# Attention phase of a fused Flamingo block: load queue for x, evacuation of one query quadrant, and placement of the next block's layer-norm steps and the softmax-free denominators

A Trainium2 kernel in Tile, reviewed for correctness before it was run.

## The reference

~~~python
import numpy as np
import jax
import jax.numpy as jnp
def _softmax(x, axis=-1):
    return jax.nn.softmax(x, axis=axis)
def _gelu(x):
    return jax.nn.gelu(x, approximate=True)
def _silu(x):
    return jax.nn.silu(x)
def _sigmoid(x):
    return jax.nn.sigmoid(x)
def _layernorm(x, axis=-1, eps=1e-05):
    m = jnp.mean(x, axis=axis, keepdims=True)
    v = jnp.var(x, axis=axis, keepdims=True)
    return (x - m) / jnp.sqrt(v + eps)
def _scatter_add(tgt, idx, src, axis=0):
    return tgt.at[idx].add(src)
def _segment_sum(src, seg, n):
    return jax.ops.segment_sum(src, seg, n)
kernel_name = 'mk_flamingo_gated_d2_seqx_r4_57d6a2'
def setup_inputs(seed: int=0):
    np.random.seed(seed)
    _w = jnp.asarray
    def _rec_inputs():
        import jax
        import jax.numpy as jnp
        _rk = jax.random.key(seed)
        x = -0.000125 + 0.9999 * jax.random.normal(jax.random.fold_in(_rk, 1), (8, 512, 512), jnp.float32)
        _lenS = 512 - jax.random.randint(jax.random.fold_in(_rk, 7), (8,), 0, max(1, 512 // 4) + 1, jnp.int32)
        _lenS2 = 64 - jax.random.randint(jax.random.fold_in(_rk, 8), (8,), 0, max(1, 64 // 4) + 1, jnp.int32)
        _ctx_2048P = jax.random.normal(jax.random.fold_in(_rk, 11), (8, 16, 512), jnp.float32)
        _ctx_2048c = jax.random.dirichlet(jax.random.fold_in(_rk, 511), 0.3 * jnp.ones((16,), jnp.float32), (8, 64))
        _ctx_2048t = jnp.einsum('bsk,bkd->bsd', _ctx_2048c, _ctx_2048P)
        _ctx_2048t = _ctx_2048t * jax.lax.rsqrt(jnp.mean(jnp.square(_ctx_2048t)) + 1e-12) * 0.953939
        ctx_2048 = -1.52775e-05 + 0.999936 * (_ctx_2048t + 0.3 * jax.random.normal(jax.random.fold_in(_rk, 611), (8, 64, 512), jnp.float32))
        _validS = jnp.arange(512)[None, :] < _lenS[:, None]
        _validS2 = jnp.arange(64)[None, :] < _lenS2[:, None]
        _causal = jnp.tril(jnp.ones((512, 512), dtype=bool))
        mask_BxS2_bk0 = jnp.logical_not(jnp.broadcast_to(_validS2[:, :], (8, 64)))
        _g = jax.random.normal(jax.random.fold_in(_rk, 9001), (2, 2), jnp.float32)
        _g = jnp.sign(_g) * jnp.maximum(jnp.abs(_g), 1.0) + (_g == 0) * 1.0
        g_xattn = _g[0]
        g_ffn = _g[1]
        return (x, ctx_2048, mask_BxS2_bk0, g_xattn, g_ffn)
    x, ctx_2048, mask_BxS2_bk0, g_xattn, g_ffn = _rec_inputs()
    def _L0_xattn_setup():
        import jax, jax.numpy as jnp
        import numpy as np
        EPS = 1e-06
        NUM_HEADS = 16
        def _feature_map(x):
            return jnp.where(x > 0, x + 1.0, jnp.exp(x))
        key = jax.random.key(seed)
        ks = jax.random.split(key, 7)
        B, L, S, D = (4, 1024, 1024, 512)
        sc = 1.0 / np.sqrt(D)
        return {'query': jax.random.normal(ks[0], (B, L, D), jnp.float32), 'kv': jax.random.normal(ks[1], (B, S, D), jnp.float32), 'Wq': jax.random.normal(ks[2], (D, D), jnp.float32) * sc, 'Wg': jax.random.normal(ks[3], (D, D), jnp.float32) * sc, 'bg': jnp.ones((D,), jnp.float32), 'Wkv': jax.random.normal(ks[4], (2 * D, D), jnp.float32) * sc, 'Wo': jax.random.normal(ks[5], (D, D), jnp.float32) * sc}
    _L0_xattn_all = _L0_xattn_setup()
    _L0_xattn_in = {k: v for k, v in _L0_xattn_all.items() if k in ('Wq', 'Wg', 'bg', 'Wkv', 'Wo')}
    del _L0_xattn_all
    def _L0_ffn_setup():
        import jax, jax.numpy as jnp
        import numpy as np
        L, N, E, H, K = (512, 8, 512, 2048, 8)
        key = jax.random.key(seed)
        ks = jax.random.split(key, 6)
        return {'x': jax.random.normal(ks[0], (L, N, E), dtype=jnp.float32), 'proj1': jax.random.normal(ks[1], (H, E), dtype=jnp.float32) * 0.02, 'proj1_bias': jax.random.normal(ks[2], (H,), dtype=jnp.float32) * 0.02, 'proj2': jax.random.normal(ks[3], (E, H), dtype=jnp.float32) * 0.02, 'proj2_bias': jax.random.normal(ks[4], (E,), dtype=jnp.float32) * 0.02, 'gate_w': jax.random.normal(ks[5], (E, K), dtype=jnp.float32)}
    _L0_ffn_all = _L0_ffn_setup()
    _L0_ffn_in = {k: v for k, v in _L0_ffn_all.items() if k in ('proj1', 'proj1_bias', 'proj2', 'proj2_bias', 'gate_w')}
    del _L0_ffn_all
    def _L1_xattn_setup():
        import jax, jax.numpy as jnp
        import numpy as np
        key = jax.random.key(seed)
        k1, k2, k3 = jax.random.split(key, 3)
        B, S, D, M = (8, 512, 512, 128)
        hidden_states = jax.random.normal(k1, (B, S, D), dtype=jnp.float32)
        memory_tokens = jax.random.normal(k2, (B, M, D), dtype=jnp.float32)
        memory_mask = jax.random.randint(k3, (B, M), 0, 2).astype(jnp.bool_)
        return {'hidden_states': hidden_states, 'memory_tokens': memory_tokens, 'memory_mask': memory_mask}
    _L1_xattn_all = _L1_xattn_setup()
    _L1_xattn_in = {k: v for k, v in _L1_xattn_all.items() if k in ()}
    del _L1_xattn_all
    def _L1_ffn_setup():
        import jax, jax.numpy as jnp
        import numpy as np
        TOP_K = 8
        NUM_GROUPS = 8
        key = jax.random.key(seed)
        ks = jax.random.split(key, 6)
        T_B, T_S, H, I, E, G = (1, 512, 512, 192, 32, NUM_GROUPS)
        hidden_states = jax.random.normal(ks[0], (T_B, T_S, H), dtype=jnp.float32)
        gate_weight = jax.random.normal(ks[1], (E, H), dtype=jnp.float32) * 0.02
        gate_up_proj = jax.random.normal(ks[2], (E, 2 * I, H), dtype=jnp.float32) * 0.02
        down_proj = jax.random.normal(ks[3], (E, H, I), dtype=jnp.float32) * 0.02
        merge_groups = jax.random.randint(ks[4], (E,), 0, G, dtype=jnp.int64)
        merge_groups = merge_groups.at[:G].set(jnp.arange(G, dtype=jnp.int64))
        dominant_experts = jax.random.randint(ks[5], (G,), 0, E, dtype=jnp.int64)
        return {'hidden_states': hidden_states, 'gate_weight': gate_weight, 'gate_up_proj': gate_up_proj, 'down_proj': down_proj, 'merge_groups': merge_groups, 'dominant_experts': dominant_experts}
    _L1_ffn_all = _L1_ffn_setup()
    _L1_ffn_in = {k: v for k, v in _L1_ffn_all.items() if k in ('gate_weight', 'gate_up_proj', 'down_proj', 'merge_groups', 'dominant_experts')}
    del _L1_ffn_all
    return {'x': x, 'ctx_2048': ctx_2048, 'mask_BxS2_bk0': mask_BxS2_bk0, 'g_xattn': g_xattn, 'g_ffn': g_ffn, 'L0_xattn_Wq': _L0_xattn_in['Wq'], 'L0_xattn_Wg': _L0_xattn_in['Wg'], 'L0_xattn_bg': _L0_xattn_in['bg'], 'L0_xattn_Wkv': _L0_xattn_in['Wkv'], 'L0_xattn_Wo': _L0_xattn_in['Wo'], 'L0_ffn_proj1': _L0_ffn_in['proj1'], 'L0_ffn_proj1_bias': _L0_ffn_in['proj1_bias'], 'L0_ffn_proj2': _L0_ffn_in['proj2'], 'L0_ffn_proj2_bias': _L0_ffn_in['proj2_bias'], 'L0_ffn_gate_w': _L0_ffn_in['gate_w'], 'L1_ffn_gate_weight': _L1_ffn_in['gate_weight'], 'L1_ffn_gate_up_proj': _L1_ffn_in['gate_up_proj'], 'L1_ffn_down_proj': _L1_ffn_in['down_proj'], 'L1_ffn_merge_groups': _L1_ffn_in['merge_groups'], 'L1_ffn_dominant_experts': _L1_ffn_in['dominant_experts']}
def reference(x, ctx_2048, mask_BxS2_bk0, g_xattn, g_ffn, L0_xattn_Wq, L0_xattn_Wg, L0_xattn_bg, L0_xattn_Wkv, L0_xattn_Wo, L0_ffn_proj1, L0_ffn_proj1_bias, L0_ffn_proj2, L0_ffn_proj2_bias, L0_ffn_gate_w, L1_ffn_gate_weight, L1_ffn_gate_up_proj, L1_ffn_down_proj, L1_ffn_merge_groups, L1_ffn_dominant_experts):
    import jax
    import jax.numpy as jnp
    def _L0_xattn_ref(query, kv, Wq, Wg, bg, Wkv, Wo):
        import jax, jax.numpy as jnp
        import numpy as np
        EPS = 1e-06
        NUM_HEADS = 16
        def _feature_map(x):
            return jnp.where(x > 0, x + 1.0, jnp.exp(x))
        B, L, D = query.shape
        S = kv.shape[1]
        H = NUM_HEADS
        hd = D // H
        q = query @ Wq.T
        gate = jax.nn.sigmoid(query @ Wg.T + bg)
        kvp = kv @ Wkv.T
        k, v = jnp.split(kvp, 2, axis=-1)
        q = _feature_map(q.reshape(B, L, H, hd).transpose(0, 2, 1, 3))
        k = _feature_map(k.reshape(B, S, H, hd).transpose(0, 2, 1, 3))
        v = v.reshape(B, S, H, hd).transpose(0, 2, 1, 3)
        kv_summary = jnp.einsum('bhsd,bhse->bhde', k, v)
        k_sum = k.sum(axis=-2)
        z = 1.0 / (jnp.einsum('bhld,bhd->bhl', q, k_sum)[..., None] + EPS)
        attn = jnp.einsum('bhld,bhde->bhle', q, kv_summary) * z
        attn = attn.transpose(0, 2, 1, 3).reshape(B, L, D)
        out = attn * gate @ Wo.T
        return out
    def _L0_ffn_ref(x, proj1, proj1_bias, proj2, proj2_bias, gate_w):
        import jax, jax.numpy as jnp
        import numpy as np
        L, N, E, H, K = (512, 8, 512, 2048, 8)
        dst = jnp.argmax(jnp.einsum('lne,ek->lnk', x, gate_w), axis=-1)
        h = jax.nn.gelu(jnp.einsum('lne,he->lnh', x, proj1) + proj1_bias, approximate=False)
        out = jnp.einsum('lnh,eh->lne', h, proj2) + proj2_bias
        del dst
        return out
    def _L1_xattn_ref(hidden_states, memory_tokens, memory_mask):
        import jax, jax.numpy as jnp
        import numpy as np
        B, S, D = hidden_states.shape
        scale = 1.0 / jnp.sqrt(jnp.asarray(D, hidden_states.dtype))
        scores = jnp.einsum('bsd,bmd->bsm', hidden_states, memory_tokens) * scale
        neg_inf = jnp.asarray(-1e+30, scores.dtype)
        scores = jnp.where(memory_mask[:, None, :], scores, neg_inf)
        attn = jax.nn.softmax(scores, axis=-1)
        readout = jnp.einsum('bsm,bmd->bsd', attn, memory_tokens)
        valid_b = jnp.any(memory_mask, axis=-1)
        out = jnp.where(valid_b[:, None, None], readout, jnp.zeros_like(readout))
        return out
    def _L1_ffn_ref(hidden_states, gate_weight, gate_up_proj, down_proj, merge_groups, dominant_experts):
        import jax, jax.numpy as jnp
        import numpy as np
        TOP_K = 8
        NUM_GROUPS = 8
        B, S, H = hidden_states.shape
        G = dominant_experts.shape[0]
        x = hidden_states.reshape(-1, H)
        logits = jnp.einsum('th,eh->te', x, gate_weight)
        probs = jax.nn.softmax(logits.astype(jnp.float32), axis=-1).astype(logits.dtype)
        top_val, top_idx = jax.lax.top_k(probs, TOP_K)
        top_val = top_val / jnp.sum(top_val, axis=-1, keepdims=True)
        sel_group = merge_groups[top_idx]
        onehot = jax.nn.one_hot(sel_group, G, dtype=top_val.dtype)
        w_tg = jnp.einsum('tk,tkg->tg', top_val, onehot)
        gu = gate_up_proj[dominant_experts]
        dn = down_proj[dominant_experts]
        h = jnp.einsum('th,goh->tgo', x, gu)
        gate, up = jnp.split(h, 2, axis=-1)
        act = jax.nn.silu(gate) * up
        y = jnp.einsum('tgi,ghi->tgh', act, dn)
        out = jnp.einsum('tg,tgh->th', w_tg, y)
        return out.reshape(B, S, H)
    x = x + jnp.tanh(g_xattn[0]) * _L0_xattn_ref(_layernorm(x, axis=-1), ctx_2048, L0_xattn_Wq, L0_xattn_Wg, L0_xattn_bg, L0_xattn_Wkv, L0_xattn_Wo)
    x = x + jnp.tanh(g_ffn[0]) * _L0_ffn_ref(_layernorm(x, axis=-1), L0_ffn_proj1, L0_ffn_proj1_bias, L0_ffn_proj2, L0_ffn_proj2_bias, L0_ffn_gate_w)
    x = x + jnp.tanh(g_xattn[1]) * _L1_xattn_ref(_layernorm(x, axis=-1), ctx_2048, mask_BxS2_bk0)
    x = x + jnp.tanh(g_ffn[1]) * _L1_ffn_ref(_layernorm(x, axis=-1), L1_ffn_gate_weight, L1_ffn_gate_up_proj, L1_ffn_down_proj, L1_ffn_merge_groups, L1_ffn_dominant_experts)
    return x
_drawn_inputs = setup_inputs
def setup_inputs(seed=0):
    import zlib
    import numpy as np
    out = dict(_drawn_inputs(seed))
    spreads = {'g_ffn': (-1.0, 0.6), 'L0_xattn_bg': (1.0, 0.6)}
    factors = {'L0_xattn_Wq': 7.965,
     'L0_ffn_proj1_bias': 8.0,
     'L0_ffn_proj2_bias': 4.607,
     'L1_ffn_gate_weight': 8.0,
     'L1_ffn_gate_up_proj': 5.568,
     'L1_ffn_down_proj': 5.603}
    for name, (base, spread) in spreads.items():
        noise = np.random.default_rng([zlib.crc32(name.encode()), seed]).standard_normal(out[name].shape)
        drawn = base * np.exp(spread * noise) if base else spread * noise
        out[name] = jnp.asarray(drawn.astype(out[name].dtype))
    for name, factor in factors.items():
        out[name] = (out[name] * factor).astype(out[name].dtype)
    return out
~~~

## The kernel before

This version passed the check below.

Parts that the change does not touch are left out, as marked.

~~~python
import math
from contextlib import ExitStack
from types import SimpleNamespace
import concourse.bass as bass
import concourse.tile as tile
from concourse import mybir
from concourse._compat import with_exitstack
from concourse.bass import ds, ts
from concourse.masks import make_identity
F32 = mybir.dt.float32
I32 = mybir.dt.int32
U8 = mybir.dt.uint8
BF16 = mybir.dt.bfloat16
AF = mybir.ActivationFunctionType
ALU = mybir.AluOpType
AX = mybir.AxisListType
PSUM = bass.MemoryType.PSUM
P = 128
B, S, D = 8, 512, 512
M = 64
NT = S // P
NC = D // P
HD = 32
DFF = 2048
NF = DFF // P
E, G, I = 32, 8, 192
NJ = G * I // P
LN_EPS = 1e-5
ATT_EPS = 1e-6
NEG = 1e30
H2 = 256
class Ordered:
    def __init__(self, tc, name, on):
        self._tc, self._engine, self._name, self._on = tc, getattr(tc.nc, name), name, on
    def __getattr__(self, name):
        f = getattr(self._engine, name)
        if self._name not in self._on:
            return f
        def call(*args, **kw):
# ... lines 40 to 68 left out
):
    in_order = {"tensor", "vector", "scalar", "gpsimd", "sync"}
    nc = SimpleNamespace(**{e: Ordered(tc, e, in_order) for e in in_order})
    stack = ctx.enter_context
    const = stack(tc.tile_pool(name="const", bufs=1))
    work = stack(tc.tile_pool(name="work", bufs=2))
    small = stack(tc.tile_pool(name="small", bufs=2))
    dram = stack(tc.tile_pool(name="dram", bufs=1, space=bass.MemoryType.DRAM))
    phase = ExitStack()
    awork = phase.enter_context(tc.tile_pool(name="attention", bufs=1))
    first = ExitStack()
    start = first.enter_context(tc.tile_pool(name="start", bufs=1))
    ps = phase.enter_context(tc.tile_pool(name="ps", bufs=4, space=PSUM))
    kvp = first.enter_context(tc.tile_pool(name="kvp", bufs=2, space=PSUM))
    bank = {"ps": ps}
    def psum(name):
        return bank["ps"].tile([P, 512], F32, tag="ps", name=name)
    def acc_bank(name):
        return bank["acc"].tile([P, 2, H2], F32, tag="acc", name=name)
    def temp(name):
        return work.tile([P, 512], F32, tag="t2", name=name, bufs=8)
    def halves(t):
        return t.rearrange("p (n t) -> p n t", t=H2)
    RING = 16
    def ring(name):
        return work.tile([P, 2, H2], F32, tag="ring", name=name, bufs=RING)
    xs = {}
    between = {
        (ph, b): dram.tile([P, NT, D], F32, tag=f"x_{ph}_{b}", name=f"x_{ph}_{b}")
        for ph in ("ff0", "ff1")
        for b in range(B)
    }
    def load_x(ph, b):
        if ph == "xa0" and b % 4 == 3:
            t = awork.tile([P, NT, D], F32, tag="x4", name=f"x_{ph}{b}")
        else:
            t = work.tile([P, NT, D], F32, tag="x", name=f"x_{ph}{b}", bufs=3)
        if ph == "xa0":
            src = x[ts(b, S), :].rearrange("(t p) d -> p t d", p=P)
        else:
            src = between[ph, b]
        nc.sync.dma_start(out=t, in_=src)
        xs[ph, b] = t
    stores = []
    def flush():
        while stores:
            store_x(*stores.pop(0))
    def store_x(ph, b):
        t = xs.pop((ph, b))
        if ph == "ff1":
            for i in range(NT):
                nc.sync.dma_start(out=out[ds(b * S + i * P, P), :], in_=t[:, i, :])
        else:
            nc.scalar.dma_start(out=between[{"xa0": "ff0", "ff0": "ff1"}[ph], b], in_=t)
    ctx_pairs = [start.tile([P, D], F32, tag=f"ctx{n}", name=f"ctx2_{n}") for n in range(B // 2)]
    w_kv = {}
    def load_ctx(pair):
        nc.sync.dma_start(out=ctx_pairs[pair], in_=ctx_in[ts(pair, P), :])
    def load_kv(what, at):
        for c in range(NC):
            t = ring(f"w_{what}{c}").rearrange("p n f -> p (n f)")
            nc.sync.dma_start(out=t, in_=wkv[ts(c, P), at : at + D])
            w_kv[what, c] = t
    load_ctx(0)
    load_ctx(1)
    load_kv("k", 0)
    load_kv("v", D)
    load_x("xa0", 0)
    load_ctx(2)
    load_ctx(3)
    zeros = start.tile([P, P], F32, tag="zeros", name="zeros")
    nc.vector.memset(zeros, 0.0)
    idle = psum("idle")
    for _ in range(6):
        nc.tensor.matmul(idle[:, 0:P], lhsT=zeros, rhs=zeros, start=True, stop=True)
    ident = const.tile([P, P], F32, tag="ident", name="ident")
    make_identity(tc.nc, ident)
    heads = awork.tile([P, HD], F32, tag="heads", name="heads")
# ... lines 147 to 149 left out
    neg_half = const.tile([P, NT], F32, tag="neg_half", name="neg_half")
    nc.vector.memset(neg_half, -0.5)
    bg_sb = const.tile([P, NC], F32, tag="bg", name="bg_sb")
    for c in range(NC):
        nc.gpsimd.dma_start(out=bg_sb[ts(c, HD), :], in_=bg.rearrange("(h e) c -> c e h", e=HD)[c])
    gates_in = const.tile([P, 4], F32, tag="gates_in", name="gates_in")
    nc.gpsimd.dma_start(out=gates_in[:, 0:2], in_=g_xattn.partition_broadcast(P))
    nc.gpsimd.dma_start(out=gates_in[:, 2:4], in_=g_ffn.partition_broadcast(P))
    bg_half = const.tile([P, NC], F32, tag="bgh", name="bg_half")
    gates = const.tile([P, 4], F32, tag="gates", name="gates")
    gates_half = const.tile([P, 4], F32, tag="gates_half", name="gates_half")
    gate_xa0, gate_xa1, gate_ff0 = gates_half[:, 0:1], gates[:, 1:2], gates[:, 2:3]
    gate_ff1 = gates_half[:, 3:4]
    GATE = {"xa0": gate_xa0, "ff0": gate_ff0, "ff1": gate_ff1}
# ... lines 164 to 177 left out
    def combine(eng, w):
        for _ in combining(eng, w):
            pass
    def open_attention(name):
        t = awork.tile([P, 7, 2, H2], F32, tag=name, name=name)
        return [t[:, k] for k in range(7)]
    w_q, w_g, w_o = (open_attention(n) for n in ("w_q", "w_g", "w_o"))
    for half in range(2):
        for j in range(2):
            rows = wq.rearrange("(c p) f -> p c f", p=P)
            nc.sync.dma_start(out=w_q[2 * half + j], in_=rows[:, ts(half, 2), ts(j, H2)])
    raw_g = []
    for c in range(NC):
        raw_g.append(ring(f"raw_g{c}").rearrange("p n f -> p (n f)"))
        nc.sync.dma_start(out=raw_g[c], in_=wg[ts(c, P), :])
    rows = wo.rearrange("(c h e) f -> c h e f", c=NC, h=NC)
    for j in range(2):
        for h in range(NC):
            nc.sync.dma_start(out=w_o[2 * (h // 2) + j][:, h % 2, :], in_=rows[:, h, :, ts(j, H2)])
    load_x("xa0", 1)
    def order_gate():
        for c in range(NC):
            t = raw_g[c].rearrange("p (c h e) -> p h c e", c=NC, h=NC)
            for j in range(2):
                dst = w_g[2 * (c // 2) + j][:, c % 2, :].rearrange("p (h c e) -> p h c e", h=2, c=NC)
                nc.scalar.copy(dst, t[:, ts(j, 2)])
        combine(nc.gpsimd, w_g)
        combine(nc.gpsimd, w_o)
    store = {
        (ph, kind, i, q): dram.tile([P, 2, H2], F32, tag=f"{ph}_{kind}{i}_{q}", name=f"{ph}_{kind}{i}_{q}")
        for ph, kind, n in (("ff0", "up", 4), ("ff0", "down", 4), ("ff1", "up", 6), ("ff1", "down", 3))
        for i in range(n)
        for q in range(7)
    }
    picked = []
    def pick_experts():
        for g in range(G):
            picked.append(nc.sync.value_load(de_sb[0:1, g : g + 1], min_val=0, max_val=E - 1))
    def pieces(lo, hi, cut):
        at = lo
# ... lines 218 to 221 left out
    def raw_p1(t, i):
        src = p1.rearrange("(c p) f -> p c f", p=P)
        for half in range(2):
            for j in range(2):
                nc.sync.dma_start(
                    out=t[2 * half + j],
                    in_=src[:, ts(half, 2), DFF // 2 * j + H2 * i : DFF // 2 * j + H2 * (i + 1)],
                )
    def raw_p2(t, i):
        src = p2.rearrange("(c p) f -> p c f", p=P)
        for half in range(2):
            for j in range(2):
                c = NF // 2 * half + 2 * i
                nc.sync.dma_start(out=t[2 * half + j], in_=src[:, c : c + 2, ts(j, H2)])
    def raw_gu(t, i):
        for g, lo, hi in pieces(H2 * i, H2 * (i + 1), H2):
            for j in range(2):
                at = j * I + lo - g * I
                for half in range(2):
                    nc.sync.dma_start(
                        out=t[2 * half + j][:, :, lo - H2 * i : hi - H2 * i],
                        in_=gu[ds(picked[g], 1), ts(half, H2), at : at + hi - lo].rearrange(
# ... lines 244 to 246 left out
    def raw_dn(t, i):
        for g, lo, hi in pieces(512 * i, 512 * (i + 1), P):
            c = lo // P - 4 * i
            for j in range(2):
                nc.sync.dma_start(
                    out=t[2 * (c // 2) + j][lo % P : (hi - 1) % P + 1, c % 2, :],
                    in_=dn[ds(picked[g], 1), lo - g * I : hi - g * I, ts(j, H2)].rearrange(
# ... lines 254 to 256 left out
    def build_weights(ph, tile7):
        todo = {
            "ff0": (("up", raw_p1, 4), ("down", raw_p2, 4)),
            "ff1": (("up", raw_gu, 6), ("down", raw_dn, 3)),
        }[ph]
        todo = [(kind, raw, i) for kind, raw, n in todo for i in range(n)]
        def load(kind, raw, i):
            t = tile7(f"{ph}_{kind}{i}")
            raw(t, i)
            return t
        t = load(*todo[0])
        yield
        for n, (kind, raw, i) in enumerate(todo):
            following = load(*todo[n + 1]) if n + 1 < len(todo) else None
            yield from combining(nc.gpsimd, t)
            for q in range(7):
                nc.sync.dma_start(out=store[ph, kind, i, q], in_=t[q])
            yield
            t = following
    def normed(ph, b, tag):
        xb = xs[ph, b]
        xnT = work.tile([P, NC, S], F32, tag="xnT", name=f"xnT_{tag}")
        mv = small.tile([P, NT, 2], F32, tag="mv", name=f"mv_{tag}")
        if ph == "xa0":
            in_order.add("vector")
        for t in range(NT):
            st = small.tile([P, 6], F32, tag="st", name=f"st_{tag}_{t}")
            nc.vector.bn_stats(st, xb[:, t, :])
            nc.vector.bn_aggr(mv[:, t, :], st)
        if b:
            in_order.discard("vector")
        var = small.tile([P, NT], F32, tag="var", name=f"var_{tag}")
        nc.vector.tensor_scalar(var, mv[:, :, 1], LN_EPS, None, ALU.add)
        rstd = small.tile([P, NT], F32, tag="rstd", name=f"rstd_{tag}")
        nc.gpsimd.tensor_tensor(rstd, var, neg_half, ALU.pow)
        if ph == "xa0" or tag.startswith("ff1"):
            yield
        xn = {}
        def norm(t):
            xn[t] = work.tile([P, D], F32, tag="xn", name=f"xn_{tag}_{t}")
            nc.vector.tensor_scalar(
                xn[t], xb[:, t, :], mv[:, t, 0:1], rstd[:, t : t + 1], ALU.subtract, ALU.mult
            )
        def turn(t):
            pt = psum(f"pt_{tag}_{t}").rearrange("p (c q) -> p c q", q=P)
            for c in range(NC):
                nc.tensor.transpose(pt[:, c, :], xn[t][:, ts(c, P)], ident)
            nc.scalar.copy(xnT[:, :, ts(t, P)], pt)
        if ph == "xa0" and b == 0:
            norm(0)
            norm(1)
            yield
            for t in range(NT):
                turn(t)
                if t + 2 < NT:
                    norm(t + 2)
                yield
            return xnT
        for t in range(NT):
            norm(t)
            turn(t)
            yield
        return xnT
    turned = [dram.tile([P, NC, M], F32, tag=f"turned{b}", name=f"turned_{b}") for b in range(B)]
    shares = [dram.tile([G * NT, P], F32, tag=f"shares{b}", name=f"shares_{b}") for b in range(B)]
    blocks = {}
    kv = {}
    def keys_values():
        ctxT, k, v, banks = {}, {}, {}, {}
        for n in range(2):
            v[n] = start.tile([P, NC, P + HD], F32, tag=f"v{n}", name=f"v_{n}")
            nc.gpsimd.memset(v[n][:, :, P : P + HD], 1.0)
        def transposed(pair):
# ... lines 330 to 332 left out
            ctxT[pair] = start.tile([P, NC, P], F32, tag="ctxT", name=f"ctxT_{pair}", bufs=4)
            nc.scalar.copy(ctxT[pair], pt)
        def projected(what, pair):
            p = banks[what, pair] = psum(f"p{what}_{pair}")
# ... lines 337 to 340 left out
        def taken(what, pair):
            p = banks.pop((what, pair))
            if what == "k":
                k[pair] = start.tile([P, D], F32, tag="k", name=f"k_{pair}", bufs=2)
                features(k[pair], p, f"k_{pair}")
            else:
                nc.scalar.copy(v[pair % 2][:, :, 0:P], p.rearrange("p (c q) -> p c q", q=P))
        def summed(pair):
            p = [kvp.tile([P, NC, H2], F32, tag="kv", name=f"pkv_{2 * pair + r}") for r in range(2)]
# ... lines 350 to 360 left out
        def kept(pair):
            for r, p in enumerate(banks.pop(("s", pair))):
                b = 2 * pair + r
                summary = awork.tile([P, NC, HD], F32, tag=f"summary{b}", name=f"summary_{b}")
                copy = nc.vector.tensor_copy if r else nc.scalar.copy
                for h in range(NC):
                    copy(summary[ts(h, HD)], p[ts(h, HD), :, ts(h, HD)])
                ksum = awork.tile([P, NC, HD], F32, tag=f"ksum{b}", name=f"ksum_{b}")
                nc.vector.tensor_tensor(
                    ksum, p[:, :, P : P + HD], heads.unsqueeze(1).to_broadcast([P, NC, HD]), ALU.mult
                )
                kv[b] = summary, ksum
        def set_aside():
            for b in range(B):
                nc.sync.dma_start(out=turned[b], in_=ctxT[b // 2][:, :, ts(b % 2, M)])
        return transposed, projected, taken, summed, kept, set_aside
    def features(dst, src, tag):
        shape = [P, *src.shape[1:]]
        e = temp(f"fe_{tag}")
        if len(shape) == 3:
            e = halves(e)
        nc.scalar.activation(e, src, AF.Relu, scale=-1.0)
        nc.scalar.activation(e, e, AF.Exp, scale=-1.0)
        nc.vector.scalar_tensor_tensor(dst, src, 0.0, e, ALU.max, ALU.add)
    def prep_xa0(b):
        xnT = yield from normed("xa0", b, f"xa0_{b}")
        yield "last"
        blocks["xa0", b] = xnT, token_combinations("xa0", b, xnT)
    def token_combinations(ph, b, xnT):
        s = work.tile([P, 4, 2, H2], F32, tag="S", name=f"S_{ph}_{b}", bufs=1)
        a11, a12 = xnT[:, 0:2, 0:H2], xnT[:, 2:4, 0:H2]
        a21, a22 = xnT[:, 0:2, H2:S], xnT[:, 2:4, H2:S]
        nc.vector.tensor_tensor(s[:, 0], a21, a22, ALU.add)
        nc.vector.tensor_tensor(s[:, 1], s[:, 0], a11, ALU.subtract)
        nc.vector.tensor_tensor(s[:, 2], a11, a21, ALU.subtract)
        nc.vector.tensor_tensor(s[:, 3], a12, s[:, 1], ALU.subtract)
        return s
    def prep_ff0(b):
        if b == 0:
            yield
        xnT = yield from normed("ff0", b, f"ff0_{b}")
        xb = xs["ff0", b]
        for t in range(NT):
            nc.gpsimd.tensor_tensor(xb[:, t, :], xb[:, t, :], b2_sb, ALU.add)
        yield "last"
        blocks["ff0", b] = xnT, token_combinations("ff0", b, xnT)
    def cross_attention(b):
        xb = xs["ff1", b]
        c2 = hpool.tile([P, D], F32, tag="ctx", name=f"ctxd_{b}", bufs=2)
        for h in range(2):
            nc.gpsimd.dma_start(out=c2[ts(h, M), :], in_=ctx_in[ts(b, M), :])
        maskf = small.tile([P, M], F32, tag="maskf", name=f"maskf_{b}")
        in_order.add("vector")
        nc.vector.tensor_copy(maskf, mask_sb[:, ts(b, M)])
        in_order.clear()
        shift = small.tile([P, M], F32, tag="shift", name=f"shift_{b}")
        nc.vector.tensor_scalar(shift, maskf, 1.0, NEG, ALU.subtract, ALU.mult)
        gate = small.tile([P, 1], F32, tag="gate", name=f"gate_{b}")
        nc.vector.reduce_max(gate, maskf, AX.X)
        nc.vector.tensor_scalar(gate, gate, gate_xa1, None, ALU.mult)
        ctxT = hpool.tile([P, NC, M], F32, tag="ctxdT", name=f"ctxdT_{b}", bufs=2)
        nc.gpsimd.dma_start(out=ctxT, in_=turned[b])
        xnT = yield from normed("ff1", b, f"xa1_{b}")
        pst = psum(f"pst_{b}")[:, 0:H2]
        for c in range(NC):
            for r in range(2):
                nc.tensor.matmul(
                    pst[ts(r, M), :],
                    lhsT=ctxT[:, c, :],
                    rhs=xnT[:, c, :].rearrange("p (u r q) -> p r u q", u=2, r=2)[:, r],
                    start=c == 0,
                    stop=c == NC - 1,
                )
        scT = hpool.tile([P, H2], F32, tag="scT", name=f"scT_{b}", bufs=1)
        nc.scalar.copy(scT, pst)
        yield
        psc = psum(f"psc_{b}")[:, 0:H2]
# ... lines 438 to 440 left out
        sc = hpool.tile([P, NT, M], F32, tag="sc", name=f"sc_{b}", bufs=1)
# ... lines 442 to 445 left out
        top = small.tile([P, NT], F32, tag="top", name=f"top_{b}")
        nc.vector.tensor_reduce(top, sc, AX.X, ALU.max, negate=True)
        yield
        total = small.tile([P, NT], F32, tag="total", name=f"total_{b}")
# ... lines 450 to 453 left out
        coef = small.tile([P, NT], F32, tag="coef", name=f"coef_{b}")
# ... lines 455 to 462 left out
        eT = hpool.tile([P, NT // 2, P], F32, tag="eT", name=f"eT_{b}", bufs=1)
        nc.scalar.copy(eT, pe)
        yield
        for t in range(NT):
# ... lines 467 to 474 left out
    def prep_ff1(b):
        yield from cross_attention(b)
        xnT = yield from normed("ff1", b, f"ff1_{b}")
        plt = psum(f"plt_{b}")[:, 0:P]
        for c in range(NC):
# ... lines 480 to 487 left out
        lT = hpool.tile([P, P], F32, tag="lT", name=f"lT_{b}", bufs=1)
        nc.scalar.copy(lT, plt)
        yield
        pl = psum(f"pl_{b}")[:, 0 : NT * E]
        nc.tensor.transpose(pl, lT, ident)
        pl = pl.rearrange("p (t e) -> p t e", e=E)
        top = small.tile([P, NT], F32, tag="rtop", name=f"rtop_{b}")
        nc.vector.tensor_reduce(top, pl, AX.X, ALU.max, negate=True)
        pr = hpool.tile([P, NT, E], F32, tag="router", name=f"router_{b}", bufs=1)
# ... lines 497 to 499 left out
        best = small.tile([P, NT, 8], F32, tag="best", name=f"best_{b}")
        rest = hpool.tile([P, NT, E], F32, tag="rest", name=f"rest_{b}", bufs=1)
# ... lines 502 to 504 left out
        total = small.tile([P, NT], F32, tag="rtotal", name=f"rtotal_{b}")
# ... lines 506 to 509 left out
        wg_e = hpool.tile([P, G, E], F32, tag="wg_e", name=f"wg_e_{b}")
        w = small.tile([P, G, NT], F32, tag="w", name=f"w_{b}")
        for t in range(NT):
            if t:
                wg_e = hpool.tile([P, G, E], F32, tag="wg_e", name=f"wg_e_{b}_{t}")
# ... lines 515 to 517 left out
            nc.vector.tensor_reduce(w[:, :, t], wg_e, AX.X, ALU.add)
        for _ in range(4 if b == 0 else 2):
            yield
        pw = psum(f"pw_{b}")[0 : G * NT, 0:P]
        nc.tensor.transpose(pw, w.rearrange("p g t -> p (g t)"), ident)
        wT = hpool.tile([G * NT, P], F32, tag="wT", name=f"wT_{b}", bufs=1)
        nc.scalar.copy(wT, pw)
        nc.scalar.dma_start(out=shares[b], in_=wT)
        yield
        for i in range(2):
            spread_share(b, i)
        yield "last"
        blocks["ff1", b] = xnT, token_combinations("ff1", b, xnT)
    spread_of = {}
    def spread_share(b, i):
        t = hpool.tile([P, 2, S], F32, tag="share", name=f"share_{b}_{i}", bufs=3)
        rows = shares[b].rearrange("(g t) q -> g (t q)", t=NT)
        for n in range(2):
            for g, lo, hi in pieces(P * (2 * i + n), P * (2 * i + n + 1), P):
                nc.sync.dma_start(
                    out=t[lo % P : (hi - 1) % P + 1, n, :],
                    in_=rows[g : g + 1, :].partition_broadcast(hi - lo),
                )
        spread_of[b, i] = t
    ORDER = (1, 2, 6, 5, 7, 4, 3)
    SLOT = {1: 0, 2: 2, 3: 3, 4: 6, 5: 1, 6: 4, 7: 5}
    BANK = {1: "x", 6: "x", 7: "x", 4: "x", 5: "w", 3: "w", 2: "z"}
    OPENS = (1, 5, 2)
    class Unit:
# ... lines 547 to 555 left out
        def mark(self, m, k):
            return dict(start=m in OPENS and k == 0, stop=True, skip_group_check=True)
    class Up(Unit):
        kind = "up"
# ... lines 560 to 582 left out
        def after(self, m, p):
            if m in (1, 6, 7):
                self.s[m] = halves(temp(f"u{m}_{self.tag}"))
                nc.scalar.copy(self.s[m], p)
            if m == 2:
                self.first = self.part(1, 1, p, self.s[1])
                next(self.first)
            if m == 6:
                held = "scalar" in in_order
                in_order.add("scalar")
                for _ in self.first:
                    pass
                if not held:
                    in_order.discard("scalar")
            if m == 7:
# ... lines 598 to 602 left out
        def rest(self, part):
            for _ in part:
                pass
    inner = {}
    def combine_inner(at, prefix=""):
# ... lines 608 to 611 left out
    INNER = ("a11", "a12", "a21", "a22", "s1", "s2")
    def open_inner(ph, b, n):
        for k in INNER:
            inner[k] = hpool.tile([P, n, H2], F32, tag=k, name=f"{k}_{ph}_{b}")
    class Ff0Up(Up):
        def part(self, r, c, p, s):
            if (r, c) == (1, 1) and self.i == 0:
                open_inner("ff0", self.b, NF // 2)
            h = inner[f"a{r}{c}"][:, ts(self.i, 2), :]
            if s is not None:
                nc.vector.tensor_tensor(h, p, s, ALU.add)
                p = h
# ... lines 624 to 629 left out
    class Ff1Up(Up):
        def part(self, r, c, p, s):
            if (r, c) == (1, 1):
                if self.i == 0:
                    open_inner("ff1", self.b, NJ // 2)
                self.g = {}
            if c == 1:
                g = halves(temp(f"g{r}_{self.tag}"))
                th = halves(temp(f"th{r}_{self.tag}"))
                if s is not None:
                    nc.vector.tensor_tensor(g, p, s, ALU.add)
                    p = g
# ... lines 642 to 647 left out
                if r == 2:
                    h = inner["a2" + "12"[self.i % 2]][:, ts(self.i // 2, 2), :]
                    nc.vector.tensor_tensor(h, self.up22, g, ALU.mult)
            else:
                h = inner[f"a{r}" + "12"[self.i % 2]][:, ts(self.i // 2, 2), :]
                u = halves(temp(f"up{r}_{self.tag}"))
                nc.vector.tensor_tensor(u, p, s, ALU.add)
                if r == 2:
                    self.up22 = u
                else:
                    nc.vector.tensor_tensor(h, u, self.g[1], ALU.mult)
                    if self.i % 2:
                        combine_inner(ts(self.i // 2, 2))
    class Down(Unit):
# ... lines 662 to 668 left out
            a = self.inner[names[m]]
            w = self.weights(m)
            for k in range(self.chunks):
                for t in range(2):
                    nc.tensor.matmul(
                        p[:, t, :],
                        lhsT=a[:, k, ts(t, P)],
                        rhs=w[k // 2][:, k % 2, :],
                        **self.mark(m, 2 * k + t),
                    )
        def after(self, m, p):
            xb = xs[self.ph, self.b]
            parts = {1: (1, 1), 2: (1, 1), 6: (1, 2), 7: (2, 2), 4: (2, 1), 3: (1, 2)}
            todo = [(parts[m], p)] if m in parts else []
            if m == 7:
                todo.append(((2, 2), self.banks["w"]))
            for (r, c), src in todo:
                dst = xb[:, ts(r - 1, 2), ts(c - 1, H2)]
                nc.vector.scalar_tensor_tensor(dst, src, GATE[self.ph], dst, ALU.mult, ALU.add)
            if m == 6:
                s2, a12 = self.inner["s2"], self.inner["a12"]
                nc.vector.tensor_tensor(s2, a12, s2, ALU.subtract)
            if m == 3:
                stores.append((self.ph, self.b))
    class QUp(Up):
        ph, i = "xa0", 0
        def __init__(self, b):
            super().__init__("xa0", b, 0)
            self.tag = f"q{b}"
            self.q = aunits.tile([P, NC, S], F32, tag="q", name=f"q_{b}", bufs=2)
        def weights(self, m):
            return (w_q[SLOT[m]],)
        def part(self, r, c, p, s):
            if s is not None:
                t = halves(temp(f"qs{r}{c}_{self.tag}"))
                nc.vector.tensor_tensor(t, p, s, ALU.add)
                p = t
            yield
            features(self.q[:, ts(c - 1, 2), ts(r - 1, H2)], p, f"{r}{c}_{self.tag}")
    class GUp(Up):
        def __init__(self, b):
            super().__init__("xa0", b, 1)
            self.tag = f"g{b}"
            self.th = aunits.tile([P, NC, S], F32, tag="th", name=f"th_{b}")
        def weights(self, m):
            return (w_g[SLOT[m]],)
        def part(self, r, c, p, s):
            dst = self.th[:, ts(c - 1, 2), ts(r - 1, H2)]
            if s is not None:
                nc.vector.tensor_tensor(dst, p, s, ALU.add)
                p = dst
            yield
            for n in range(2):
                f = 2 * (c - 1) + n
                nc.scalar.activation(dst[:, n, :], p[:, n, :], AF.Tanh, bias=bg_half[:, f : f + 1], scale=0.5)
    over = {}
    def denominators(b, q):
        pd = psum(f"pd_{b}")
        for c in range(NC):
            nc.tensor.matmul(pd[ts(c, HD), :], lhsT=kv[b][1][:, c, :], rhs=q[:, c, :], start=True, stop=True)
            in_order.add("tensor")
        in_order.discard("tensor")
        z = temp(f"z_{b}")
        nc.vector.tensor_scalar(z, pd, ATT_EPS, None, ALU.add)
        yield
        for r in range(2):
            nc.vector.reciprocal(z[:, ts(r, H2)], z[:, ts(r, H2)])
            yield
        over[b] = dram.tile([P, S], F32, tag=f"over{b}", name=f"over_{b}")
        nc.sync.dma_start(out=over[b], in_=z)
        yield
    def spread(b):
        rows = over[b].rearrange("(c h k) t -> c k h t", c=NC, k=8)
        over[b] = aunits.tile([P, NC, S], F32, tag="over", name=f"spread_{b}")
        for c in range(NC):
            nc.sync.dma_start(out=over[b][ts(c, HD)], in_=rows[c, 0].partition_broadcast(HD))
    def gated(b, th, half):
        for h in (2 * half, 2 * half + 1):
# ... lines 747 to 760 left out
    def attended(b, th, pn):
        if b < B - 1:
            a = aunits.tile([P, 2, 2, 2, H2], F32, tag="a", name=f"a_{b}")
        else:
            a = work.tile([P, NC, S], F32, tag="xnT", name=f"a_{b}").rearrange(
                "p (r c) (n t) -> p r c n t", c=2, n=2
            )
        for h in range(NC):
            nc.vector.tensor_tensor(
                a[:, :, h // 2, h % 2, :], halves(th[:, h, :]), halves(pn[h]), ALU.mult
            )
        for k in ("s1", "s2"):
            inner["x" + k] = aunits.tile([P, 2, H2], F32, tag=k, name=f"{k}_xa0_{b}")
# ... lines 774 to 777 left out
    class ODown(Down):
        def __init__(self, b):
            super().__init__("xa0", b, 2)
            self.prefix = "x"
        def weights(self, m):
# ... lines 783 to 792 left out
    work_list = (
        [("xa0", b, prep_xa0(b)) for b in range(B)]
        + [("ff0", b, prep_ff0(b)) for b in range(B)]
        + [("ff1", b, prep_ff1(b)) for b in range(B)]
    )
    ready = set()
    def some(prep):
        if prep not in ready and next(prep, None) == "last":
            ready.add(prep)
    transposed, projected, taken, summed, kept, set_aside = keys_values()
    b1_sb = const.tile([P, NF], F32, tag="b1", name="b1_sb")
    nc.gpsimd.dma_start(out=b1_sb, in_=b1)
    b2_sb = const.tile([P, D], F32, tag="b2", name="b2_sb")
    nc.gpsimd.dma_start(out=b2_sb, in_=b2.partition_broadcast(P))
    mask_sb = const.tile([P, B * M], U8, tag="mask", name="mask_sb")
    nc.gpsimd.dma_start(out=mask_sb, in_=mask.partition_broadcast(P))
    de_sb = const.tile([1, G], I32, tag="de", name="de_sb")
    nc.gpsimd.dma_start(out=de_sb, in_=de)
    prep = work_list[0][2]
    transposed(0)
    transposed(1)
# ... lines 814 to 821 left out
    taken("v", 1)
    next(prep)
    transposed(2)
    transposed(3)
    summed(0)
    projected("k", 2)
    next(prep)
    kept(0)
    next(prep)
    next(prep)
    taken("k", 2)
    summed(1)
# ... lines 834 to 840 left out
    summed(2)
    projected("v", 3)
    kept(2)
    taken("v", 3)
    next(prep)
    summed(3)
    kept(3)
    for _ in prep:
        pass
    set_aside()
    first.close()
    bank["acc"] = phase.enter_context(tc.tile_pool(name="acc", bufs=4, space=PSUM, reuse_waits="tile"))
    aunits = phase.enter_context(tc.tile_pool(name="attention_units", bufs=1, reuse_waits="tile"))
    in_order -= {"tensor", "vector", "scalar"}
    builder = build_weights("ff0", lambda name: [ring(f"raw_{name}_{q}") for q in range(7)])
    done = None
    ticks = iter(range(10**6))
    def tick():
        if next(ticks) % 3 == 2:
            next(builder, None)
    for b in range(B):
        prep = work_list[b + 1][2]
        if b == B // 2 + 1:
            nc.vector.tensor_scalar(b2_sb, b2_sb, gate_ff0, None, ALU.mult)
        q = QUp(b)
        for n, (u, m) in enumerate(steps([q])):
            u.step(m)
            if done and n in (1, 3):
                gated(done[0], done[2], n // 2)
            if b == B - 1 and n == 1:
                load_x("ff0", 0)
            if n == 4:
                flush()
                some(prep)
            tick()
        if done:
            attended(done[0], done[2], numerators(*done[0:2]))
        g = GUp(b)
        den = denominators(b, q.q)
        for n, (u, m) in enumerate(steps([g])):
            u.step(m)
            in_order.discard("tensor")
            tick()
            if n == 1:
                if b + 2 < B:
                    load_x("xa0", b + 2)
                elif b + 1 == B:
                    load_x("ff0", 1)
            if b == B - 1 and n > 2:
                next(den, None)
            if n == 5:
                some(prep)
        if not done:
            for _ in den:
                pass
            spread(b)
        if b == B - 1:
            spread(b)
            pn = numerators(b, q.q)
        for n, (u, m) in enumerate(steps([ODown(done[0])] if done else [])):
            u.step(m)
            in_order.discard("tensor")
            if b < B - 1:
                next(den, None)
                if n == 6:
                    spread(b)
            elif n in (1, 2):
                gated(b, g.th, n - 1)
            elif n == 4:
                attended(b, g.th, pn)
            if n in (0, 2, 4):
                some(prep)
            tick()
        for _ in prep:
            pass
        done = b, q.q, g.th
    for _ in builder:
        pass
    def units_of(ph, b):
        if ph == "ff0":
            return [Ff0Up(ph, b, i) for i in range(4)] + [Down(ph, b, NF // 2)]
        return [Ff1Up(ph, b, i) for i in range(6)] + [Down(ph, b, NJ // 2)]
    later = []
    plan = []
    for n in range(B, 3 * B):
        plan += [(u, m, n) for u, m in steps(units_of(*work_list[n][0:2]), later)]
    plan += [(u, m, 3 * B - 1) for u, m in later]
    ring_w = {}
    def load_steps():
        for u, m, _ in plan:
            key = (u.ph, u.kind, u.b, u.i, m)
            ring_w[key] = []
            for i in [u.i] if u.kind == "up" else range(u.chunks // 2):
                t = ring(f"w_{u.ph}_{u.kind}_{u.b}_{i}_{m}")
                nc.sync.dma_start(out=t, in_=store[u.ph, u.kind, i, SLOT[m]])
                ring_w[key].append(t)
                yield
    loads = load_steps()
    for _ in range(RING):
        next(loads)
    for u, m in [*steps([ODown(B - 1)]), *late]:
        u.step(m)
    late.clear()
    flush()
    phase.close()
    bank.update(
        ps=stack(tc.tile_pool(name="ff_ps", bufs=3, space=PSUM, reuse_waits="tile")),
        acc=stack(tc.tile_pool(name="ff_acc", bufs=5, space=PSUM, reuse_waits="tile")),
    )
    hpool = stack(tc.tile_pool(name="inner", bufs=1, reuse_waits="tile"))
    router_sb = hpool.tile([P, NC, E], F32, tag="router_w", name="router_sb")
    nc.gpsimd.dma_start(out=router_sb, in_=router.rearrange("(c p) e -> p c e", p=P))
    of_group = hpool.tile([P, G, E], F32, tag="of_group", name="of_group")
    mg_i = hpool.tile([P, E], I32, tag="mg_i", name="mg_i")
    nc.gpsimd.dma_start(out=mg_i, in_=mg.rearrange("e o -> o e").partition_broadcast(P))
    mg_f = hpool.tile([P, E], F32, tag="mg_f", name="mg_f")
    def groups():
        nc.vector.tensor_copy(mg_f, mg_i)
        for g in range(G):
            nc.vector.tensor_scalar(of_group[:, g, :], mg_f, float(g), None, ALU.is_equal)
    in_order &= {"sync"}
    build = ExitStack()
    buildp = build.enter_context(tc.tile_pool(name="build", bufs=2, reuse_waits="tile"))
    def build_tiles(name):
        t = buildp.tile([P, 7, 2, H2], F32, tag="build", name=f"build_{name}")
        return [t[:, q] for q in range(7)]
    pick_experts()
    builder = build_weights("ff1", build_tiles)
    def steps_of(ph, b, _):
        return 5 if ph == "ff0" else 21 if b else 23
    at, held = None, False
    for u, m, n in plan:
        if n != at:
            if n > B:
                in_order.clear()
            if at is not None and n < 3 * B:
                for _ in work_list[n][2]:
                    pass
            at, k, held = n, 0, False
        u.step(m)
        for _ in range(1 if u.kind == "up" else u.chunks // 2):
            next(loads, None)
        k += 1
        if k == 6:
            flush()
        if u.kind == "up" and u.ph == "ff1" and m == 5 and u.i < 4:
            spread_share(u.b, u.i + 2)
        if k % 4 == 0:
            next(builder, None)
        if n + 1 == 3 * B:
            continue
        if n == B + 2 and k == 10:
            groups()
        if k == 20 and n + 2 < 3 * B:
            load_x(*work_list[n + 2][0:2])
        prep = work_list[n + 1][2]
        if held:
            if u.kind == "down" and u.b == work_list[n][1] and m == 2:
                for _ in prep:
                    pass
            continue
        until = sum(p == n for _, _, p in plan) - 6
        count = steps_of(*work_list[n + 1])
        if k * count // until > (k - 1) * count // until:
            held = next(prep, None) == "last"
    flush()
    build.close()
def kernel(**inputs):
# ... lines 1009 to 1035 left out
    for name, v in laid_out.items():
        v = np.ascontiguousarray(v)
        arrays[f"in_{name}"] = v
        args.append(
            nc.dram_tensor(f"in_{name}", v.shape, U8 if v.dtype == bool else mybir.dt.from_np(v.dtype), kind="ExternalInput").ap()
        )
    args.append(nc.dram_tensor("out", (B * S, D), F32, kind="ExternalOutput").ap())
# ... lines 1043 to 1047 left out
~~~

## The change

The change re-times the linear-attention phase. Loads of `x` from the third batch on move to the scalar queue, so they no longer sit in the ordered sync stream. The query quadrant that needs no addend is copied out of PSUM at once, so that its accumulation bank is free before the feature map runs. The next block's normalisation is pulled out of the query unit and spread over the gate and output units, with the first feed-forward block split after its statistics, and the last batch's denominators start one step later and are drained before use.

~~~diff
--- before.py
+++ after.py
@@ -106,9 +106,10 @@
         if ph == "xa0":
             src = x[ts(b, S), :].rearrange("(t p) d -> p t d", p=P)
         else:
             src = between[ph, b]
-        nc.sync.dma_start(out=t, in_=src)
+        queue = nc.scalar if ph == "xa0" and b > 1 else nc.sync
+        queue.dma_start(out=t, in_=src)
         xs[ph, b] = t
     stores = []
     def flush():
         while stores:
@@ -288,9 +289,9 @@
         var = small.tile([P, NT], F32, tag="var", name=f"var_{tag}")
         nc.vector.tensor_scalar(var, mv[:, :, 1], LN_EPS, None, ALU.add)
         rstd = small.tile([P, NT], F32, tag="rstd", name=f"rstd_{tag}")
         nc.gpsimd.tensor_tensor(rstd, var, neg_half, ALU.pow)
-        if ph == "xa0" or tag.startswith("ff1"):
+        if ph == "xa0" or tag.startswith("ff1") or tag == "ff0_0":
             yield
         xn = {}
         def norm(t):
             xn[t] = work.tile([P, D], F32, tag="xn", name=f"xn_{tag}_{t}")
@@ -395,10 +396,8 @@
         nc.vector.tensor_tensor(s[:, 2], a11, a21, ALU.subtract)
         nc.vector.tensor_tensor(s[:, 3], a12, s[:, 1], ALU.subtract)
         return s
     def prep_ff0(b):
-        if b == 0:
-            yield
         xnT = yield from normed("ff0", b, f"ff0_{b}")
         xb = xs["ff0", b]
         for t in range(NT):
             nc.gpsimd.tensor_tensor(xb[:, t, :], xb[:, t, :], b2_sb, ALU.add)
@@ -698,12 +697,14 @@
             self.q = aunits.tile([P, NC, S], F32, tag="q", name=f"q_{b}", bufs=2)
         def weights(self, m):
             return (w_q[SLOT[m]],)
         def part(self, r, c, p, s):
+            t = halves(temp(f"qs{r}{c}_{self.tag}"))
             if s is not None:
-                t = halves(temp(f"qs{r}{c}_{self.tag}"))
                 nc.vector.tensor_tensor(t, p, s, ALU.add)
-                p = t
+            else:
+                nc.scalar.copy(t, p)
+            p = t
             yield
             features(self.q[:, ts(c - 1, 2), ts(r - 1, H2)], p, f"{r}{c}_{self.tag}")
     class GUp(Up):
         def __init__(self, b):
@@ -870,9 +871,8 @@
             if b == B - 1 and n == 1:
                 load_x("ff0", 0)
             if n == 4:
                 flush()
-                some(prep)
             tick()
         if done:
             attended(done[0], done[2], numerators(*done[0:2]))
         g = GUp(b)
@@ -885,17 +885,19 @@
                 if b + 2 < B:
                     load_x("xa0", b + 2)
                 elif b + 1 == B:
                     load_x("ff0", 1)
-            if b == B - 1 and n > 2:
+            if b == B - 1 and n > 3:
                 next(den, None)
-            if n == 5:
+            if n == 3 or n > 3 and not done:
                 some(prep)
         if not done:
             for _ in den:
                 pass
             spread(b)
         if b == B - 1:
+            for _ in den:
+                pass
             spread(b)
             pn = numerators(b, q.q)
         for n, (u, m) in enumerate(steps([ODown(done[0])] if done else [])):
             u.step(m)
@@ -907,9 +909,9 @@
             elif n in (1, 2):
                 gated(b, g.th, n - 1)
             elif n == 4:
                 attended(b, g.th, pn)
-            if n in (0, 2, 4):
+            if n in (0, 1, 3, 5):
                 some(prep)
             tick()
         for _ in prep:
             pass
~~~

## The check

The check is the build for the chip, then a run in the instruction-level simulator with its race detector on. The run must end, and the outputs must be finite and agree with the reference within bounds. The ways it can end:

A. it passes
B. a data race: two accesses to the same memory (SBUF, PSUM or DRAM) that nothing orders, a PSUM bank conflict among them
C. a semaphore race: a wait that different increments can meet, or an increment or clear that is not ordered with a wait and can change what the wait sees
D. deadlock or hang: instructions wait on each other for ever, whether the build finds the cycle, the simulator stops, or the run times out
E. NaN or inf turns up in an output or on the way
F. wrong values: finite, but they differ from the reference by more than the check allows
G. a read of memory that was never written or still holds another tile's data, or an access out of bounds
H. the build refuses the kernel: no space, an operand or instruction that the hardware rules do not allow, or a check of the builder such as low-precision accumulation
I. the chip stops the program with an error

## The review, before the run

**x loads on the scalar queue.** Tag `x` has 3 slots, and batches 3 and 7 use `x4`. The load of x4 comes at b=2, G step 1. It reuses x0's slot, and x0's store was issued by `flush()` at b=2, Q step 4. x5 and x6 follow the same pattern, and x7 follows x3. Every release precedes its load in the code, and Tile makes the waits across queues. Safe.

**QUp.part.** Only the quadrant with `s is None` changes. `nc.scalar.copy(t, p)` has equal [P, 2, 256] F32 shapes. It costs one more of the 8 `t2` slots, and each is consumed within a few operations. Values are unchanged. Safe.

**Denominators.** For b=7 three `next(den)` run at n=4..6, then `for _ in den: pass` finishes. `over[7]` therefore exists before `spread(b)`. Batch 0 drains as before, and the middle batches get seven calls before `n == 6`. Safe.

**Prep for batches 1..7.** There is one call in G and four in ODown, then the drain. `blocks` is set before the next QUp. `numerators(*done[0:2])` is consumed at once by `attended`, before these turns. Safe.

**Prep of ff0 batch 0, in trip b=7.** This place deserves the least trust. `load_x("ff0", 0)` at Q step 1 precedes the first use, so the data exists. The slots need working out.

- `ps` has `bufs=4`, and each [P, 512] F32 tile is one whole bank, by the Trainium skill's PSUM page.
- The body of `numerators` is not shown. However, `attended` reads `halves(pn[h])` for four h, which fits four `psum(...)` tiles read directly by VectorE. In that case `pn = numerators(b, q.q)` holds all four `ps` slots until `attended(b, g.th, pn)` at ODown step 4.
- `xnT` has `bufs=2`. For the last batch `attended` also takes its `a` from that tag: `a = work.tile([P, NC, S], F32, tag="xnT", name=f"a_{b}")`.

Before the change, the single call at G step 5 ran statistics, `norm(0)` and `turn(0)`. So `pt_ff0_0_0` and the first write of `xnT_ff0_0` both preceded the numerators.

Now `n == 3 or n > 3 and not done` gives one call in G, because `done` is set. The new `or tag == "ff0_0"` makes that call stop after `rstd`. `turn(0)` moves to ODown step 0, after `pn`.

First-write order in code is now:
- `ps`: pd_7, pn_0, pn_1, pn_2, pn_3, pt_ff0_0_0, …
- `xnT`: xnT_7, xnT_ff0_0, a_7.

Following the waits:
1. `pt_ff0_0_0` needs a `ps` slot, so it needs some pn tile to be released.
2. The only reader of each pn tile is the multiply in `attended`, which writes `a_7`.
3. `a_7` cannot be first written before `xnT_ff0_0`, because both share tag `xnT`.
4. `xnT_ff0_0` is first written by `nc.scalar.copy(xnT[:, :, ts(t, P)], pt)`, which needs `pt_ff0_0_0`.

That is a closed cycle. Reordering ready work does not help, since both tags keep code order. A free `xnT` slot from batch 6 does not help either, because `a_7` may not overtake. The build should find that nothing can be scheduled. The remaining doubt is whether the hidden `numerators` copies its banks out first, which would break step 2.

**Races and numerics.** No manual semaphore is touched and no dependence is dropped. The arithmetic is the same.

A 14%, B 2%, C 1%, D 77%, E 1%, F 2%, G 1%, H 2%, I 0%.

Forecast: D

## The result

The version deadlocked.

~~~text
DeadlockException: Deadlock detected!
Tile xn_ff0_0_2_2749 (needed by I-2750, InstTensorScalarPtr from kernel.py::298) is waiting for a slot of tag 'xn' of pool 'work' (bufs=2); all of that tag's slots are held by xn_ff0_0_0_2710, xn_ff0_0_1_2726.
Tile pt_ff0_0_0_2712 (needed by I-2713, InstMatmult from kernel.py::304) is waiting for a slot of tag 'ps' of pool 'ps' (bufs=4); all of that tag's slots are held by pn0_7_2684, pn1_7_2685, pn2_7_2686, pn3_7_2687.
Tile w_ff0_up_0_2_6_2985 (needed by I-2986, InstDMACopy from kernel.py::40) is waiting for a slot of tag 'ring' of pool 'work' (bufs=16); all of that tag's slots are held by w_ff0_up_0_0_1_2801, w_ff0_up_0_0_2_2803, w_ff0_up_0_0_3_2815, w_ff0_up_0_0_4_2813, w_ff0_up_0_0_5_2807, w_ff0_up_0_0_6_2805, w_ff0_up_0_0_7_2809, w_ff0_up_0_1_1_2811, w_ff0_up_0_1_2_2817, w_ff0_up_0_1_3_2829, w_ff0_up_0_1_4_2827, w_ff0_up_0_1_5_2821, w_ff0_up_0_1_6_2819, w_ff0_up_0_1_7_2823, w_ff0_up_0_2_1_2825, w_ff0_up_0_2_2_2831.
If the tiles on a line above must be live at the same time, raise bufs= for their tag or give some of them another tag.
  line 1045, in kernel: with tile.TileContext(nc) as tc:
~~~

## The repair

A later version passed the same check. Against the failing version:

~~~diff
--- before.py
+++ after.py
@@ -904,19 +904,19 @@
             in_order.discard("tensor")
             if b < B - 1:
                 next(den, None)
                 if n == 6:
                     spread(b)
             elif n in (1, 2):
                 gated(b, g.th, n - 1)
             elif n == 4:
                 attended(b, g.th, pn)
-            if n in (0, 1, 3, 5):
+            if n in ((0, 1, 3, 5) if b < B - 1 else (4, 5, 6)):
                 some(prep)
             tick()
         for _ in prep:
             pass
         done = b, q.q, g.th
     for _ in builder:
         pass
     def units_of(ph, b):
         if ph == "ff0":
~~~

## Why

The fault is the placement of the first feed-forward block's transposes in the last attention trip, b=7. It comes from a new `yield` for which trip 7 got no extra call. `if ph == "xa0" or tag.startswith("ff1") or tag == "ff0_0":` ends the first call of the preparation after `rstd`. No second call before `numerators` makes up for it. The call at Q step 4 was removed along with the leading `yield` of `prep_ff0` that used it up. The gate steps give that trip one call, as the old `if n == 5:` did: `if n == 3 or n > 3 and not done:` holds once because `done` is set. `turn(0)` therefore moves to ODown step 0.

**Code order in trip 7**
1. The gate steps run, including one preparation call (statistics and `rstd`).
2. `pn = numerators(b, q.q)` writes `pn0_7` to `pn3_7` (2684 to 2687).
3. ODown step 0 writes `xn_ff0_0_0` (2710), then `pt_ff0_0_0` (2712), and then makes the first write of the tag `xnT` tile of ff0 batch 0.
4. Step 1 writes `xn_ff0_0_1` (2726).
5. Step 3 writes `xn_ff0_0_2` (2749).
6. Step 4 calls `attended(b, g.th, pn)`. It reads `pn` and first writes `a_7`, which for this batch also has tag `xnT`.

**The cycle**
- The holders come first: the four `pn` tiles fill tag `ps` (bufs=4).
- `pt_ff0_0_0` comes later and waits for one of them, as the tool's line for `pt_ff0_0_0_2712` says.
- The `pn` tiles are freed by the multiplies in `attended`, which come later still.
- Those multiplies write `a_7`, which is behind the ff0 `xnT` tile in its tag's order.
- That tile is first written by `nc.scalar.copy(xnT[:, :, ts(t, P)], pt)`, which needs `pt_ff0_0_0`.

The other two lines of the message follow from this. `xn_ff0_0_0` and `xn_ff0_0_1` wait for their transposes, so `xn_ff0_0_2` gets no slot of two. The ring holds 7 + 7 + 2 = 16 prefetched weights, and the seventeenth load (`w_ff0_up_0_2_6`) waits for the feed-forward units to free one. Those units need the stuck block.

The version before supports this reading. It also placed turns 1 and 2 between `numerators` and `attended`, and it passed. There, however, the G step 5 call ran `norm(0)` and `turn(0)` together, before `pn`. The `xnT` tile was then already written and `a_7` could follow, so four held `pn` banks were not fatal by themselves.

**The repair.** `if n in ((0, 1, 3, 5) if b < B - 1 else (4, 5, 6)):` makes the first turn of trip 7 come at step 4. In that step `attended` stands above `some(prep)`. The order becomes pn, `a_7`, then `pt_ff0_0_0` and the ff0 `xnT` tile, so every waiter stands behind its holder's last reader. This cures the cycle. The new yield and the new G condition both stay.

The `b < B - 1` branch is unchanged, and the repaired version passed with it. Those trips, where they have numerators, consume `numerators(*done[0:2])` at once and keep `a` in its own tag. The scalar-queue loads, the copy in `QUp.part` and the draining of `den` survive untouched, and none of them is a link of the cycle.

The tool's hint to raise `bufs=` does not fit `ps`. Its four one-bank tiles and the four of `acc` already use the eight banks the Trainium skill gives under "PSUM — Partial Sum Buffer".

**Not settled.** The message prints no line for `a_7` or `xnT`. A second edge of the same shape would exist if VectorE were held in code order, because `attended` stands behind the stuck `xn_ff0_0_2`. The printed `in_order -= {"tensor", "vector", "scalar"}` speaks against that. The repair removes both edges, so it does not tell them apart. The body of `numerators` is not printed; the message shows only that its tiles hold `ps`.

## On a chip

The fault cannot reach a chip in this form, because the exception is raised during the build, at `with tile.TileContext(nc) as tc:`, and no program results. It is not a false alarm, since no slot assignment that keeps this order of first writes and these `bufs` counts exists. This rests on the tool message and the code; no skill page treats it.

## The review in hindsight

The forecast was right and named the mechanism. The deciding step was to write out the first-write order for two tags side by side, "`ps`: pd_7, pn_0, pn_1, pn_2, pn_3, pt_ff0_0_0" and "`xnT`: xnT_7, xnT_ff0_0, a_7", and to notice that the last batch's `a` borrows tag `xnT`. Comparing this with the old placement, where `turn(0)` ran before `pn`, turned a suspicion into a cycle.

The one doubt it kept, that `numerators` might copy its banks out, was fair because that body is not printed. The message closed it by listing `pn0_7` to `pn3_7` as the holders of `ps`.

There is one small inaccuracy. "Prep for batches 1..7. There is one call in G and four in ODown" does not hold for batch 1. In trip 0 `done` is None, so `n == 3 or n > 3 and not done` gives four calls in G, and there are no ODown steps. This did no harm. The review did not look at tag `xn`, which the message also shows full; that is a consequence of the same cycle.

## What to carry to other kernels

When a change moves a generator's steps relative to other work, write the new first-write order for every tag the two share, and place each tile's last reader in that order. Look especially for a special case that borrows another tag on the last trip, since it makes a tile wait behind tiles that it does not queue with on the other trips. If a group of tiles fills its tag, nothing that needs that tag may stand between the group and its reader when the reader's own output queues behind that work. Where all eight PSUM banks are taken and no other pool can spare one, more PSUM slots are not to be had, and the cycle must be cut elsewhere; here it was cut by the order of the code.
